# A change to a kernel

A Trainium2 kernel in raw Bass for eight cores. Each change is traced through the code before it is run; then its result is given, and at the end why.

## The inputs

The reference program's inputs, by name, type and shape, before any split over the cores:

~~~text
L0_attn_x: float32 [8, 4096, 1024]
L0_attn_Wg: float32 [1536, 1024]
L0_attn_Wi: float32 [1536, 1024]
L0_attn_conv_w: float32 [1536, 1, 4]
L0_attn_conv_b: float32 [1536]
L0_attn_lru_Wi: float32 [1536, 1536]
L0_attn_lru_bi: float32 [1536]
L0_attn_lru_Wg: float32 [1536, 1536]
L0_attn_lru_bg: float32 [1536]
L0_attn_lam: float32 [1536]
L0_attn_Wo: float32 [1024, 1536]
L0_ffn_W_r: float32 [1024, 1024]
L0_ffn_W_k: float32 [1024, 1024]
L0_ffn_W_v: float32 [1024, 1024]
L0_ffn_mu_r: float32 [1024]
L0_ffn_mu_k: float32 [1024]
~~~

## The kernel

This version passes the check below. Lines that stand in the diff are not repeated here, as marked.

~~~python
import numpy as np
import concourse.bass as bass
import concourse.mybir as mybir
from contextlib import ExitStack
from concourse.bass_utils import run_bass_kernel_spmd
F32 = mybir.dt.float32
BF16 = mybir.dt.bfloat16
F16 = mybir.dt.float16
AF = mybir.ActivationFunctionType
ALU = mybir.AluOpType
D, H = 1024, 1536
ND, NH = 8, 12
N_CORES = 8
T, HT, BT = 1024, 512, 128
NB = T // BT
XP = T + 16
UP = T + 4
# ... lines 18 to 67 stand in the diff
WPOS = {(nm, j): i for i, (nm, j, _) in enumerate(WORDER)}
NKEPT = 2 * NH + ND + 2 * NH
KEPT = ("wi", "wg", "wk", "lwi", "lwg")
def build_program(S):
    NCH = S // T
    assert S % T == 0
    nc = bass.Bass("TRN2", target_bir_lowering=False)
    x_d = nc.dram_tensor("x", [D, S], F32, kind="ExternalInput")
    xt_d = nc.dram_tensor("xt", [S, D], F32, kind="ExternalInput")
    out_d = nc.dram_tensor("out", [D, S], F32, kind="ExternalOutput")
    cvec_d = nc.dram_tensor("cvec", [128, 112], F32, kind="ExternalInput")
    w_in = {nm: nc.dram_tensor(nm, [nb * 128, K], F32, kind="ExternalInput")
            for nm, (nb, K) in GEOM.items()}
    w_scr = {nm: nc.dram_tensor(nm + "_s", [GEOM[nm][0] * 128, GEOM[nm][1]], BF16,
                                kind="Internal") for nm in KEPT}
    stack = ExitStack()
    def sb(name, shape, dt):
        return stack.enter_context(nc.sbuf_tensor(name, shape, dt))
    xn = [sb(f"xn{i}", [128, ND * XP], BF16) for i in range(2)]
    xs = sb("xs", [128, ND * T], BF16)
    ka = sb("ka", [128, ND * T], BF16)
    y = sb("y", [128, NH * T], BF16)
    gg = sb("gg", [128, NH * T], BF16)
    u = sb("u", [128, N_U * UP], BF16)
    hist = sb("hist", [128, NH * 4], BF16)
# ... lines 93 to 104 stand in the diff
    s_half, bi_h, bg_h, hc = (sc[:, k * NH:(k + 1) * NH] for k in range(4))
    omu = sc[:, 4 * NH:]
    cb = sb("cb", [128, 2], F32)
    bst = sb("bst", [128, 2 * 12], F32)
    mv = sb("mv", [128, NB * 2], F32)
# ... lines 110 to 117 stand in the diff
    d_f = [sem(f"d_f{b}") for b in range(NB)]
    d_w = [sem(f"d_w{s}") for s in range(RING)]
    d_xt = [sem(f"d_xt{s}") for s in range(N_XT)]
    d_tp = [sem(f"d_tp{s}") for s in range(N_XTN)]
    d_xa = [sem(f"d_xa{s}") for s in range(N_XA)]
    d_o = [sem(f"d_o{s}") for s in range(N_XA)]
    d_s = [sem(f"d_s{s}") for s in range(RING)]
    p = sem("p")
    p_t = sem("p_t")
    g_id = sem("g_id")
    v_ms = sem("v_ms")
    v_bs = sem("v_bs")
    v_mv = sem("v_mv")
    v_rs = sem("v_rs")
    v_ln = sem("v_ln")
    v_ev = sem("v_ev")
    v_cc = sem("v_cc")
    v_y = sem("v_y")
    v_xr = sem("v_xr")
    v_xk = sem("v_xk")
    v_halo = sem("v_halo")
    v_ig = sem("v_ig")
    v_xb = sem("v_xb")
    v_scan = sem("v_scan")
    v_hc = sem("v_hc")
    v_gh = sem("v_gh")
    v_e = sem("v_e")
    v_xe = sem("v_xe")
    v_o = sem("v_o")
    a_c = sem("a_c")
    a_sd = sem("a_sd")
    a_xtn = sem("a_xtn")
    a_ev = sem("a_ev")
    a_hr = sem("a_hr")
    a_u = sem("a_u")
    a_w3 = sem("a_w3")
    a_hs = sem("a_hs")
    a_re = sem("a_re")
    a_ka = sem("a_ka")
    a_gg = sem("a_gg")
    a_sr = sem("a_sr")
    a_sk = sem("a_sk")
    a_ti = sem("a_ti")
    a_tg = sem("a_tg")
    a_al = sem("a_al")
    a_sq = sem("a_sq")
    a_be = sem("a_be")
# ... lines 165 to 175 stand in the diff
        b = (j % N_U) * UP + lo
        return u[:, b:b + n]
    def tokens(c, b):
        if c == 0 and b >= N_XT:
            return xa[:, (b - N_XT) * D:(b - N_XT + 1) * D]
        s = b if c == 0 else (NB * (c - 1) + b) % N_XT
        return xt[:, s * D:(s + 1) * D]
    def normal(b):
        return xtn[:, (b % N_XTN) * D:(b % N_XTN + 1) * D]
    def wslot(c, m):
        return (NW * c + m) % RING
    def wview(c, nm, j):
        s = wslot(c, WPOS[nm, j])
        return ring[:, s * H: s * H + GEOM[nm][1]]
    def landed(n, slots):
        return 16 * (n // slots + 1)
    def tokens_landed(e, c, b):
        if c == 0:
            e.wait_ge(d_f[b], 16)
# ... lines 195 to 213 stand in the diff
    def ln_set(c, b):
        if c == 0:
            return b + 1
# ... lines 217 to 308 stand in the diff
            st = bst[:, 12 * (i % 2):12 * (i % 2) + 12]
            tokens_landed(e, c, b)
            if i >= 2:
                e.wait_ge(v_mv, i - 1)
            for k in range(2):
                e.bn_stats(st[:, 6 * k:6 * k + 6], tokens(c, b)[:, k * 512:(k + 1) * 512]
                           ).then_inc(v_bs, 1)
            if c > 0:
                e.wait_ge(a_sd, ln_set(c - 1, b))
                e.wait_ge(v_ln, ln_set(c - 1, b))
            e.wait_ge(v_bs, 2 * i + 2)
            e.bn_aggr(mv[:, 2 * b:2 * b + 2], st).then_inc(v_mv, 1)
        def scales(c, lo, hi):
            e.wait_ge(v_mv, NB * c + hi)
            e.wait_ge(a_sd, ln_set(c, lo))
            if c > 0:
                e.wait_ge(a_xtn, NB * (c - 1) + hi)
            e.reciprocal(rstd[:, lo:hi], sd[:, lo:hi]).then_inc(v_rs, 1)
            e.wait_ge(v_rs, ln_set(c, lo))
# ... lines 328 to 407 stand in the diff
        e.memset(hist[:], 0.0).then_inc(v_ms, 1)
        e.memset(xn_tiles(0, 0, ND, 15, 1), 0.0).then_inc(v_ms, 1)
        e.wait_ge(v_ms, 5)
        stats(0, 0)
        for b in range(NB):
# ... lines 413 to 429 stand in the diff
                for b in range(3):
                    stats(c + 1, b)
# ... lines 432 to 461 stand in the diff
        def normalize(c, b):
            i = NB * c + b
            e.wait_ge(v_ln, ln_set(c, b))
            if i >= NB + N_XTN:
# ... lines 466 to 472 stand in the diff
        def deviation(c, lo, hi):
            e.wait_ge(v_mv, NB * c + hi)
            if c > 0:
# ... lines 476 to 593 stand in the diff
        e.activation(s_half, cv[:, 60:72], AF.Exp).then_inc(a_c, 1)
        e.wait_ge(a_c, 1)
        e.activation(s_half, s_half, AF.Ln, bias=1.0).then_inc(a_c, 1)
        e.wait_ge(a_c, 2)
        e.activation(s_half, s_half, AF.Copy, scale=-4.0).then_inc(a_c, 1)
        e.activation(bi_h, cv[:, 72:84], AF.Copy, scale=0.5).then_inc(a_c, 1)
        e.activation(bg_h, cv[:, 84:96], AF.Copy, scale=0.5).then_inc(a_c, 1)
        e.activation(omu, cv[:, 96:112], AF.Copy, scale=-1.0, bias=1.0
                     ).then_inc(a_c, 1)
        e.wait_ge(a_c, 6)
        deviation(0, 0, 1)
        for b in range(NB + 1):
            if b + 1 < NB:
# ... lines 607 to 631 stand in the diff
                    deviation(c + 1, 0, 3)
                elif 3 <= j < 6:
                    normalize(c + 1, j - 3)
                elif j == 6:
# ... lines 636 to 662 stand in the diff
        e.memset(ident[:], 1.0).then_inc(g_id, 1)
        e.wait_ge(g_id, 1)
        e.affine_select(ident[:], ident[:], [[-1, 128]], ALU.is_equal, 0.0, base=0,
                        channel_multiplier=1).then_inc(g_id, 1)
        for c in range(NCH):
            for m, (nm, j, _) in enumerate(WORDER):
# ... lines 669 to 678 stand in the diff
                    src = w_in[nm]
                else:
                    src = w_scr[nm]
                    if c == 1:
                        e.wait_ge(d_s[m % RING], landed(m, RING))
                e.dma_start(wview(c, nm, j), src.ap()[j * 128:(j + 1) * 128, :]
                            ).then_inc(d_w[s], 16)
    def sync_program(e):
        def load_tokens(c, b):
            n = NB * (c - 1) + b
            if n >= N_XT:
                e.wait_ge(a_xtn, NB + n - N_XT + 1)
            else:
                e.wait_ge(a_xtn, n + 1)
            t0 = c * T + b * BT
            e.dma_start(tokens(c, b), xt_d.ap()[t0:t0 + BT, :]
                        ).then_inc(d_xt[n % N_XT], 16)
        def transpose_block(c, b):
# ... lines 697 to 716 stand in the diff
                e.wait_ge(d_w[m % RING], landed(m, RING))
                e.dma_start(w_scr[nm].ap()[j * 128:(j + 1) * 128, :],
                            wview(0, nm, j)).then_inc(d_s[m % RING], 16)
        e.dma_start(cv[:], cvec_d.ap()[:, :]).then_inc(d_cv, 16)
        for b in range(NB):
            e.dma_start(tokens(0, b), xt_d.ap()[b * BT:(b + 1) * BT, :]
                        ).then_inc(d_f[b], 16)
        for c in range(NCH):
            last = c + 1 == NCH
            if c == 0:
                store_weights(0, NH)
            if not last:
                for b in range(N_XT):
                    load_tokens(c + 1, b)
            if c == 0:
                store_weights(NH, 2 * NH + ND)
            if not last:
                for b in range(NB // 2):
                    transpose_block(c + 1, b)
                    load_tokens(c + 1, b + N_XT)
                    if c == 0:
                        store_weights(2 * NH + ND + 2 * b, 2 * NH + ND + 2 * b + 2)
            if c == 0:
                store_weights(2 * NH + ND + NB, NKEPT)
                e.wait_ge(a_xtn, NB)
            for i in range(N_XA):
                load_residual(c, i)
            for s, step in enumerate(TAIL):
                if not last and s == 0:
                    transpose_block(c + 1, 4)
                    load_tokens(c + 1, NB - 1)
                elif not last and 2 <= s < 5:
# ... lines 749 to 761 stand in the diff
        blk.vector(vector_program)
        blk.gpsimd(gpsimd_program)
        blk.sync(sync_program)
    return nc
def _blk(W, nb, K):
    a = np.asarray(W, dtype=np.float32).reshape(nb, 128, K // 128, 128)
    a = a.transpose(0, 3, 2, 1)
    return np.ascontiguousarray(a.reshape(nb * 128, K))
def make_inputs(x_b, Wg, Wi, conv_w, conv_b, lru_Wi, lru_bi, lru_Wg, lru_bg,
                lam, Wo, W_r, W_k, W_v, mu_r, mu_k):
    cv = np.zeros((128, 112), np.float32)
    cv[:, 0:48] = np.asarray(conv_w, np.float32).reshape(NH, 128, 4) \
        .transpose(1, 0, 2).reshape(128, 48)
    cv[:, 48:60] = np.asarray(conv_b, np.float32).reshape(NH, 128).T
    cv[:, 60:72] = np.asarray(lam, np.float32).reshape(NH, 128).T
    cv[:, 72:84] = np.asarray(lru_bi, np.float32).reshape(NH, 128).T
    cv[:, 84:96] = np.asarray(lru_bg, np.float32).reshape(NH, 128).T
    cv[:, 96:104] = np.asarray(mu_r, np.float32).reshape(ND, 128).T
    cv[:, 104:112] = np.asarray(mu_k, np.float32).reshape(ND, 128).T
    shared = {
        "cvec": cv,
        "wg": _blk(Wg, NH, D),
        "wi": _blk(Wi, NH, D),
        "lwi": _blk(lru_Wi, NH, H),
        "lwg": _blk(lru_Wg, NH, H),
        "wo": _blk(Wo, ND, H),
        "wr": _blk(W_r, ND, D),
        "wk": _blk(W_k, ND, D),
        "wv": _blk(W_v, ND, D),
    }
    m = dict(shared)
    m["x"] = np.ascontiguousarray(np.asarray(x_b, np.float32).T)
    m["xt"] = np.ascontiguousarray(np.asarray(x_b, np.float32))
    return m
def kernel(L0_attn_x, L0_attn_Wg, L0_attn_Wi, L0_attn_conv_w, L0_attn_conv_b,
           L0_attn_lru_Wi, L0_attn_lru_bi, L0_attn_lru_Wg, L0_attn_lru_bg,
           L0_attn_lam, L0_attn_Wo, L0_ffn_W_r, L0_ffn_W_k, L0_ffn_W_v,
           L0_ffn_mu_r, L0_ffn_mu_k):
    x = np.asarray(L0_attn_x, np.float32)
    B, S, _ = x.shape
    nc = build_program(S)
    in_maps = []
    for b in range(B):
        in_maps.append(make_inputs(
            x[b], L0_attn_Wg, L0_attn_Wi, L0_attn_conv_w, L0_attn_conv_b,
            L0_attn_lru_Wi, L0_attn_lru_bi, L0_attn_lru_Wg, L0_attn_lru_bg,
            L0_attn_lam, L0_attn_Wo, L0_ffn_W_r, L0_ffn_W_k, L0_ffn_W_v,
            L0_ffn_mu_r, L0_ffn_mu_k))
    res = run_bass_kernel_spmd(nc, in_maps, core_ids=list(range(N_CORES)))
    out = np.stack([np.ascontiguousarray(np.asarray(r["out"]).T)
                    for r in res.results], axis=0)
    return out.astype(np.float32)
~~~

## The check

Each version is built for the chip and then run in the instruction-level simulator with its race detector on. The run must end, and the outputs must be finite and agree with the reference within bounds. A version can fail by a data race, a semaphore race, a deadlock, NaN or inf, wrong values, a read of memory that it has not written, or a refusal by the build. The simulator fills memory that was never written with NaN and refuses most reads of bytes that still belong to an earlier tile. The race detector takes semaphore waits and drains, with what follows from them, as order. Queue order serves between TensorE's matmuls and transposes, except in the row-tile case below; on another engine it does not order a compute instruction's write after an earlier compute instruction's read, whatever the distance. It also counts as data races, when nothing orders them, two engines on one PSUM bank and 32-partition quadrant, reads included; two matmuls from different row tiles of one tiling mode into one bank and quadrant; and two Pool instructions in which different Q7 cores both read or both write the same 16 partitions, the cores being counted from each operand's start partition. A wait on an engine's compute instruction covers its earlier compute instructions. Most reads of SBUF or PSUM bytes last written under another tensor's name are refused, padding included.

## Change 1, to the kernel above

~~~diff
--- before.py
+++ after.py
@@ -18,50 +18,52 @@
 RING = 7
 LAG = 3
 AHEAD = 2
-N_U, N_XT, N_XTN, N_XA, N_TMP, N_AL, N_TT, N_TG = 3, 3, 2, 10, 3, 6, 7, 2
-BATCHES = ((0, 4), (4, 8), (8, 12), (12, 16), (16, 20), (20, 22), (22, 24))
+N_U, N_XT, N_XTN, N_XA, N_TMP, N_AL, N_TT, N_TG = 2, 3, 2, 5, 2, 3, 3, 1
+BATCHES = ((0, 2), (2, 4), (4, 6), (6, 8), (8, 10), (10, 11), (11, 12))
 GEOM = {
     "wi": (NH, D), "wr": (ND, D), "wg": (NH, D),
     "lwi": (NH, H), "lwg": (NH, H),
     "wk": (ND, D), "wv": (ND, D), "wo": (ND, H),
 }
-G_K, G_L, G_TAIL = 48, 64, 112
-def g_u(j, h):
-    return 4 * j + 2 * h
-def g_g(j, h):
-    return 4 * j + 2 * h + 1
+P_K, P_L, P_TAIL = 24, 32, 56
 def tail_steps():
-    steps = [[("r", j, h) for j in range(AHEAD) for h in range(2)]]
+    steps = [[("r", j) for j in range(AHEAD)]]
     for s in range(ND + LAG):
         step = []
-        for h in range(2):
-            if s < ND:
-                step.append(("v", s, h))
-            if s + AHEAD < ND:
-                step.append(("r", s + AHEAD, h))
+        if s < ND:
+            step.append(("v", s))
+        if s + AHEAD < ND:
+            step.append(("r", s + AHEAD))
         if s >= LAG:
-            step += [("o", s - LAG, 0), ("o", s - LAG, 1)]
+            step.append(("o", s - LAG))
         steps.append(step)
     return steps
 TAIL = tail_steps()
 LN_SETS = ((0, 3), (3, 4), (4, 7), (7, 8))
-G_T = {}
+P_T = {}
 for _step in TAIL:
     for _t in _step:
-        G_T[_t] = G_TAIL + len(G_T)
-T_G = {n: t for t, n in G_T.items()}
-NG = G_TAIL + len(G_T)
+        P_T[_t] = P_TAIL + len(P_T)
+T_P = {n: t for t, n in P_T.items()}
+NP = P_TAIL + len(P_T)
+NG = 2 * NP
+def first_done(n):
+    if n < P_K:
+        return 4 * (n // 2) + n % 2 + 1
+    return 2 * n + 1
+def pair_done(n):
+    if n < P_K:
+        return 4 * (n // 2) + n % 2 + 3
+    return 2 * n + 2
 def weight_order():
     o = []
     for j in range(NH):
-        o += [("wi", j, g_u(j, 1)), ("wg", j, g_g(j, 1))]
-    o += [("wk", j, G_K + 2 * j + 1) for j in range(ND)]
+        o += [("wi", j, 2 * j), ("wg", j, 2 * j + 1)]
+    o += [("wk", j, P_K + j) for j in range(ND)]
     for j in range(NH):
-        o += [("lwi", j, G_L + 4 * j + 2), ("lwg", j, G_L + 4 * j + 3)]
+        o += [("lwi", j, P_L + 2 * j), ("lwg", j, P_L + 2 * j + 1)]
     for step in TAIL:
-        for kind, j, h in step:
-            if h == 0:
-                o.append(("w" + kind, j, G_T[kind, j, 1]))
+        o += [("w" + kind, j, P_T[kind, j]) for kind, j in step]
     return o
 WORDER = weight_order()
 NW = len(WORDER)
@@ -93,12 +95,12 @@
     ring = sb("ring", [128, RING * H], BF16)
     xt = sb("xt_sb", [128, N_XT * D], F32)
     xtn = sb("xtn", [128, N_XTN * D], BF16)
-    xa = sb("xa", [128, N_XA * HT], F32)
-    tmp = sb("tmp", [128, N_TMP * HT], F32)
-    al = sb("al", [128, N_AL * HT], F32)
-    sh = sb("sh", [128, 2 * HT], F32)
-    tt = sb("tt", [128, N_TT * HT], F16)
-    tg = sb("tg", [128, N_TG * HT], F16)
+    xa = sb("xa", [128, N_XA * T], F32)
+    tmp = sb("tmp", [128, N_TMP * T], F32)
+    al = sb("al", [128, N_AL * T], F32)
+    sh = sb("sh", [128, T], F32)
+    tt = sb("tt", [128, N_TT * T], F16)
+    tg = sb("tg", [128, N_TG * T], F16)
     cv = sb("cv", [128, 112], F32)
     ident = sb("ident", [128, 128], BF16)
     sc = sb("sc", [128, 4 * NH + 2 * ND], F32)
@@ -110,8 +112,8 @@
     sd = sb("sd", [128, NB], F32)
     rstd = sb("rstd", [128, NB], F32)
     nmr = sb("nmr", [128, NB], F32)
-    psum = [stack.enter_context(nc.psum_tensor(f"pb{i}", [128, HT], F32))
-            for i in range(8)]
+    psum = [stack.enter_context(nc.psum_tensor(f"pb{i}", [128, T], F32))
+            for i in range(4)]
     def sem(name):
         return stack.enter_context(nc.semaphore("sem_" + name))
     d_cv = sem("d_cv")
@@ -165,11 +167,13 @@
     a_tr = sem("a_tr")
     def half(buf, j, h):
         return buf[:, j * T + h * HT: j * T + (h + 1) * HT]
+    def tile(buf, j):
+        return buf[:, j * T:(j + 1) * T]
     def slot(buf, i, n):
-        return buf[:, (i % n) * HT:(i % n + 1) * HT]
-    def xnv(c, j, h, back=0):
-        b = j * XP + 16 + h * HT - back
-        return xn[c % 2][:, b:b + HT]
+        return buf[:, (i % n) * T:(i % n + 1) * T]
+    def xnv(c, j, lo, n):
+        b = j * XP + 16 + lo
+        return xn[c % 2][:, b:b + n]
     def xn_tiles(c, lo, hi, col, n):
         return xn[c % 2].rearrange("p (j n) -> p j n", j=ND)[:, lo:hi, col:col + n]
     def uv(j, lo, n):
@@ -195,19 +199,18 @@
         else:
             n = NB * (c - 1) + b
             e.wait_ge(d_xt[n % N_XT], landed(n, N_XT))
-    def on_vector(b, k):
-        return k == 1 and b % 2 == 1
+    def on_vector(b):
+        return b in (2, 5)
     EV = {}
     for b in range(NB):
-        for k in range(2):
-            EV[b, k] = 1 + len([t for t in EV if on_vector(*t) == on_vector(b, k)])
-    def first_evicted(e, b, k):
-        e.wait_ge(v_ev if on_vector(b, k) else a_ev, EV[b, k])
-    def evict_first(e, b, k):
-        e.wait_ge(p_t, 2 * b + k + 1)
-        src = psum[2 * (b % 4) + k][:, :].rearrange("p (j n) -> p j n", j=4)
-        dst = xn_tiles(0, 4 * k, 4 * k + 4, 16 + b * BT, BT)
-        if on_vector(b, k):
+        EV[b] = 1 + len([t for t in EV if on_vector(t) == on_vector(b)])
+    def first_evicted(e, b):
+        e.wait_ge(v_ev if on_vector(b) else a_ev, EV[b])
+    def evict_first(e, b):
+        e.wait_ge(p_t, b + 1)
+        src = psum[2 + b % 2].rearrange("p (j n) -> p j n", j=ND)
+        dst = xn_tiles(0, 0, ND, 16 + b * BT, BT)
+        if on_vector(b):
             e.tensor_copy(dst, src).then_inc(v_ev, 1)
         else:
             e.activation(dst, src, AF.Copy).then_inc(a_ev, 1)
@@ -217,92 +220,95 @@
         return NB + 4 * (c - 1) + [lo <= b < hi for lo, hi in LN_SETS].index(True) + 1
     def xn_landed(e, c, h):
         if c == 0:
-            for b, k in ((4 * h + 3, 0), (4 * h + 3, 1)):
-                first_evicted(e, b, k)
+            for b in ((2, 3), (5, 7))[h]:
+                first_evicted(e, b)
             return
         for b in (4 * h + 2, 4 * h + 3):
             n = NB * (c - 1) + b
             e.wait_ge(d_tp[n % N_XTN], landed(n, N_XTN))
     def tensor_program(e):
-        def bank_free(c, n):
-            n -= 8
+        def banks_free(c, n):
+            n -= 4
             if n < 0:
-                c, n = c - 1, n + NG
+                c, n = c - 1, n + NP
             if c < 0:
                 return
-            if n < G_K:
-                e.wait_ge(a_gg if n % 2 else a_w3, 24 * c + n // 2 + 1)
-            elif n < G_L:
-                e.wait_ge(a_re, 16 * c + n - G_K + 1)
-            elif n < G_TAIL:
-                e.wait_ge(a_tg if n % 2 else a_ti, 24 * c + (n - G_L) // 2 + 1)
+            if n < P_K:
+                e.wait_ge(a_gg if n % 2 else a_w3, 12 * c + n // 2 + 1)
+            elif n < P_L:
+                e.wait_ge(a_re, 8 * c + n - P_K + 1)
+            elif n < P_TAIL:
+                e.wait_ge(a_tg if n % 2 else a_ti, 12 * c + (n - P_L) // 2 + 1)
             else:
-                kind, j, h = T_G[n]
-                if kind == "r":
-                    e.wait_ge(a_tr, 16 * c + 2 * j + h + 1)
-                elif kind == "v":
-                    e.wait_ge(v_e, 16 * c + 2 * j + h + 1)
-                else:
-                    e.wait_ge(v_o, 16 * c + 2 * j + h + 1)
+                kind, j = T_P[n]
+                e.wait_ge({"r": a_tr, "v": v_e, "o": v_o}[kind], 8 * c + j + 1)
         def group(c, n, nm, j, h, moving, ready):
-            m = WPOS[nm, j]
             if h == 0:
+                m = WPOS[nm, j]
                 e.wait_ge(d_w[wslot(c, m)], landed(NW * c + m, RING))
-            bank_free(c, n)
+                banks_free(c, n)
             w = wview(c, nm, j)
             nk = GEOM[nm][1] // 128
             for k in range(nk):
-                if j == 0 and ready is not None:
+                if j == 0 and h == 0 and ready is not None:
                     ready(k)
-                mm = e.matmul(psum[n % 8][:, :], w[:, k * 128:(k + 1) * 128],
-                              moving(k), start=(k == 0), stop=(k == nk - 1))
+                mm = e.matmul(psum[n % 4][:, h * HT:(h + 1) * HT],
+                              w[:, k * 128:(k + 1) * 128], moving(k, h),
+                              start=(k == 0), stop=(k == nk - 1))
             mm.then_inc(p, 1)
-        e.wait_ge(g_id, 2)
-        for b in range(NB):
+        def transpose_first(b):
             e.wait_ge(a_xtn, b + 1)
+            if b >= 2:
+                first_evicted(e, b - 2)
             for j in range(ND):
-                if b >= 4 and j % 4 == 0:
-                    first_evicted(e, b - 4, j // 4)
-                q = j % 4
-                mm = e.matmul(psum[2 * (b % 4) + j // 4][:, q * 128:(q + 1) * 128],
+                mm = e.matmul(psum[2 + b % 2][:, j * BT:(j + 1) * BT],
                               normal(b)[:, j * 128:(j + 1) * 128], ident[:, :],
                               start=True, stop=True)
-                if q == 3:
-                    mm.then_inc(p_t, 1)
+            mm.then_inc(p_t, 1)
+        e.wait_ge(g_id, 2)
+        for b in range(4):
+            transpose_first(b)
         for c in range(NCH):
             for j in range(NH):
                 for h in range(2):
                     if j == 0:
-                        if c == 0 and h == 0:
-                            first_evicted(e, 5, 0)
-                            first_evicted(e, 5, 1)
                         xn_landed(e, c, h)
-                    group(c, g_u(j, h), "wi", j, h, lambda k: xnv(c, k, h), None)
-                    group(c, g_g(j, h), "wg", j, h, lambda k: xnv(c, k, h), None)
+                    group(c, 2 * j, "wi", j, h,
+                          lambda k, h: xnv(c, k, h * HT, HT), None)
+                    if c == 0 and j == 0 and h == 0:
+                        transpose_first(4)
+                        transpose_first(5)
+                    group(c, 2 * j + 1, "wg", j, h,
+                          lambda k, h: xnv(c, k, h * HT, HT), None)
+                    if c == 0 and j == 0 and h == 0:
+                        transpose_first(6)
+                        transpose_first(7)
+                        first_evicted(e, 5)
+                        first_evicted(e, 7)
             for j in range(ND):
                 for h in range(2):
-                    group(c, G_K + 2 * j + h, "wk", j, h,
-                          lambda k: half(xs, k, h),
-                          lambda k: e.wait_ge(v_xk, 16 * c + 8 * h + k + 1))
+                    group(c, P_K + j, "wk", j, h, lambda k, h: half(xs, k, h),
+                          lambda k: e.wait_ge(v_xk, 8 * c + k + 1))
             for j in range(NH):
                 for h in range(2):
-                    q = 2 * j + h
-                    group(c, G_L + 2 * q, "lwi", j, h, lambda k: half(y, k, h),
-                          lambda k: e.wait_ge(v_y, 24 * c + 2 * k + h + 1))
-                    group(c, G_L + 2 * q + 1, "lwg", j, h,
-                          lambda k: half(y, k, h), None)
+                    group(c, P_L + 2 * j, "lwi", j, h, lambda k, h: half(y, k, h),
+                          lambda k: e.wait_ge(v_y, 12 * c + k + 1))
+                for h in range(2):
+                    group(c, P_L + 2 * j + 1, "lwg", j, h,
+                          lambda k, h: half(y, k, h), None)
             for step in TAIL:
-                for kind, j, h in step:
-                    n = G_T[kind, j, h]
-                    if kind == "r":
-                        group(c, n, "wr", j, h, lambda k: half(xs, k, h),
-                              lambda k: e.wait_ge(v_xr, 16 * c + 8 * h + k + 1))
-                    elif kind == "v":
-                        group(c, n, "wv", j, h, lambda k: half(ka, k, h),
-                              lambda k: e.wait_ge(a_ka, 16 * c + 2 * k + h + 1))
-                    else:
-                        group(c, n, "wo", j, h, lambda k: half(gg, k, h),
-                              lambda k: e.wait_ge(v_gh, 24 * c + 2 * k + h + 1))
+                for kind, j in step:
+                    for h in range(2):
+                        n = P_T[kind, j]
+                        if kind == "r":
+                            group(c, n, "wr", j, h, lambda k, h: half(xs, k, h),
+                                  lambda k: e.wait_ge(v_xr, 8 * c + k + 1))
+                        elif kind == "v":
+                            group(c, n, "wv", j, h, lambda k, h: half(ka, k, h),
+                                  lambda k: e.wait_ge(a_ka, 8 * c + k + 1))
+                        else:
+                            group(c, n, "wo", j, h, lambda k, h: half(gg, k, h),
+                                  lambda k: e.wait_ge(v_gh, 12 * c + k + 1))
     def vector_program(e):
         def stats(c, b):
             i = NB * c + b
@@ -328,80 +334,74 @@
             e.scalar_tensor_tensor(nmr[:, lo:hi], mv[:, 2 * lo:2 * hi:2], -1.0,
                                    rstd[:, lo:hi], ALU.mult, ALU.mult
                                    ).then_inc(v_ln, 1)
-        def shift_k(c, i):
-            j, h = i % 8, i // 8
-            e.wait_ge(a_sk, 16 * c + i + 1)
-            e.scalar_tensor_tensor(half(xs, j, h), xnv(c, j, h),
-                                   cv[:, 104 + j:105 + j], slot(sh, i, 2),
-                                   ALU.mult, ALU.add).then_inc(v_xk, 1)
-        def shift_r(c, i):
-            j, h = i % 8, i // 8
-            e.wait_ge(a_sr, 16 * c + i + 1)
-            e.scalar_tensor_tensor(half(xs, j, h), xnv(c, j, h),
-                                   cv[:, 96 + j:97 + j], slot(sh, i, 2),
-                                   ALU.mult, ALU.add).then_inc(v_xr, 1)
-        def conv(c, j, h):
-            i = 24 * c + 2 * j + h
-            t = slot(tmp, 2 * j + h, N_TMP)
+        def shift_k(c, j):
+            e.wait_ge(a_sk, 8 * c + j + 1)
+            e.scalar_tensor_tensor(tile(xs, j), xnv(c, j, 0, T), cv[:, 104 + j:105 + j],
+                                   sh[:, :], ALU.mult, ALU.add).then_inc(v_xk, 1)
+        def shift_r(c, j):
+            e.wait_ge(a_sr, 8 * c + j + 1)
+            e.scalar_tensor_tensor(tile(xs, j), xnv(c, j, 0, T), cv[:, 96 + j:97 + j],
+                                   sh[:, :], ALU.mult, ALU.add).then_inc(v_xr, 1)
+        def conv(c, j):
+            i = 12 * c + j
+            t = slot(tmp, j, N_TMP)
             e.wait_ge(a_w3, i + 1)
             for tap in (2, 1):
                 if tap == 1:
                     e.wait_ge(v_cc, 2 * i + 1)
-                e.scalar_tensor_tensor(t, uv(j, h * HT + tap, HT),
+                e.scalar_tensor_tensor(t, uv(j, tap, T),
                                        cv[:, 4 * j + tap:4 * j + tap + 1], t,
                                        ALU.mult, ALU.add).then_inc(v_cc, 1)
             e.wait_ge(v_cc, 2 * i + 2)
-            e.scalar_tensor_tensor(half(y, j, h), uv(j, h * HT, HT),
-                                   cv[:, 4 * j:4 * j + 1], t,
+            e.scalar_tensor_tensor(tile(y, j), uv(j, 0, T), cv[:, 4 * j:4 * j + 1], t,
                                    ALU.mult, ALU.add).then_inc(v_y, 1)
-        def recur(c, q):
-            j, h = q // 2, q % 2
-            i = 24 * c + q
-            b = slot(tmp, q, N_TMP)
+        def recur(c, j):
+            i = 12 * c + j
+            b = slot(tmp, j, N_TMP)
             e.wait_ge(a_be, i + 1)
-            e.scalar_tensor_tensor(b, slot(tt, 40 * c + q, N_TT), 1.0, b,
+            e.scalar_tensor_tensor(b, slot(tt, 20 * c + j, N_TT), 1.0, b,
                                    ALU.add, ALU.mult).then_inc(v_ig, 1)
             e.wait_ge(v_ig, i + 1)
-            e.tensor_mul(b, b, half(y, j, h)).then_inc(v_xb, 1)
+            e.tensor_mul(b, b, tile(y, j)).then_inc(v_xb, 1)
             e.wait_ge(v_xb, i + 1)
-            if h == 0:
-                first = hc[:, j:j + 1]
-                if c > 0:
-                    e.wait_ge(v_hc, 12 * (c - 1) + j + 1)
-            else:
-                o = ((q - 1) % N_TMP) * HT + HT - 1
-                first = tmp[:, o:o + 1]
-                e.wait_ge(v_scan, i)
-            e.tensor_tensor_scan(b, slot(al, q, N_AL), b, first, ALU.mult, ALU.add
-                                 ).then_inc(v_scan, 1)
+            if c > 0:
+                e.wait_ge(v_hc, 12 * (c - 1) + j + 1)
+            e.tensor_tensor_scan(b, slot(al, j, N_AL), b, hc[:, j:j + 1],
+                                 ALU.mult, ALU.add).then_inc(v_scan, 1)
             e.wait_ge(v_scan, i + 1)
-            if h == 1:
-                e.tensor_copy(hc[:, j:j + 1], b[:, HT - 1:HT]).then_inc(v_hc, 1)
+            e.tensor_copy(hc[:, j:j + 1], b[:, T - 1:T]).then_inc(v_hc, 1)
             e.wait_ge(a_gg, i + 1)
-            e.tensor_mul(half(gg, j, h), half(gg, j, h), b).then_inc(v_gh, 1)
-        def gated(c, j, h):
-            i = 2 * j + h
-            r = 16 * c + i
-            t = slot(tmp, i, N_TMP)
-            if i >= N_TMP:
+            e.tensor_mul(tile(gg, j), tile(gg, j), b).then_inc(v_gh, 1)
+        def gated(c, j):
+            r = 8 * c + j
+            n = P_T["v", j]
+            t = slot(tmp, j, N_TMP)
+            if j >= N_TMP:
                 e.wait_ge(v_xe, r - N_TMP + 1)
             else:
-                e.wait_ge(v_gh, 24 * c + 24)
+                e.wait_ge(v_gh, 12 * c + 12)
             e.wait_ge(a_tr, r + 1)
-            e.wait_ge(p, NG * c + G_T["v", j, h] + 1)
-            e.scalar_tensor_tensor(t, slot(tt, 40 * c + 24 + i, N_TT), 1.0,
-                                   psum[G_T["v", j, h] % 8][:, :], ALU.add, ALU.mult
+            e.wait_ge(p, NG * c + pair_done(n))
+            e.scalar_tensor_tensor(t, slot(tt, 20 * c + 12 + j, N_TT), 1.0,
+                                   psum[n % 4][:, :], ALU.add, ALU.mult
                                    ).then_inc(v_e, 1)
             e.wait_ge(v_e, r + 1)
             e.wait_ge(d_xa[r % N_XA], landed(r, N_XA))
             a = slot(xa, r, N_XA)
             e.tensor_add(a, a, t).then_inc(v_xe, 1)
-        def output(c, j, h):
-            r = 16 * c + 2 * j + h
+        def output(c, j):
+            r = 8 * c + j
+            n = P_T["o", j]
             a = slot(xa, r, N_XA)
-            e.wait_ge(p, NG * c + G_T["o", j, h] + 1)
             e.wait_ge(v_xe, r + 1)
-            e.tensor_add(a, a, psum[G_T["o", j, h] % 8][:, :]).then_inc(v_o, 1)
+            if r + 1 < 8 * NCH:
+                e.wait_ge(p, NG * c + pair_done(n))
+                e.tensor_add(a, a, psum[n % 4][:, :]).then_inc(v_o, 1)
+                return
+            e.wait_ge(p, NG * c + first_done(n))
+            e.tensor_add(a[:, :HT], a[:, :HT], psum[n % 4][:, :HT]).then_inc(v_o, 1)
+            e.wait_ge(p, NG * c + pair_done(n))
+            e.tensor_add(a[:, HT:], a[:, HT:], psum[n % 4][:, HT:]).then_inc(v_o, 1)
         e.memset(cb[:, 0:1], 0.25 * 1.000001).then_inc(v_ms, 1)
         e.memset(cb[:, 1:2], 1e-5).then_inc(v_ms, 1)
         e.memset(hc, 0.0).then_inc(v_ms, 1)
@@ -413,17 +413,14 @@
             if b + 1 < NB:
                 stats(0, b + 1)
             scales(0, b, b + 1)
-            if b >= 2 and on_vector(b - 1, 1):
-                evict_first(e, b - 1, 1)
-        evict_first(e, NB - 1, 1)
+            if b >= 1 and on_vector(b - 1):
+                evict_first(e, b - 1)
         for c in range(NCH):
             last = c + 1 == NCH
             for j in range(NH):
-                conv(c, j, 0)
-                conv(c, j, 1)
+                conv(c, j)
                 if j < ND:
-                    shift_k(c, 2 * j)
-                    shift_k(c, 2 * j + 1)
+                    shift_k(c, j)
             if not last:
                 e.tensor_copy(xn_tiles(c + 1, 0, ND, 15, 1),
                               xn_tiles(c, 0, ND, 15 + T, 1)).then_inc(v_halo, 1)
@@ -432,30 +429,29 @@
                 scales(c + 1, 0, 3)
                 stats(c + 1, 3)
                 scales(c + 1, 3, 4)
-            for i in range(4):
-                shift_r(c, i)
-            for lo, hi in BATCHES:
-                for q in range(lo, hi):
-                    recur(c, q)
-                    if hi < 20 and q >= lo + 2:
-                        i = hi + 2 * (q - lo - 2)
-                        if i < 16:
-                            shift_r(c, i)
-                            shift_r(c, i + 1)
-                    if last:
-                        continue
-                    if 9 <= q < 12:
-                        stats(c + 1, q - 5)
-                    elif q == 15:
-                        scales(c + 1, 4, 7)
-                    elif q == 21:
-                        stats(c + 1, 7)
+            shift_r(c, 0)
+            shift_r(c, 1)
+            for j in range(NH):
+                recur(c, j)
+                if j + 2 < ND:
+                    shift_r(c, j + 2)
+                if last:
+                    continue
+                if j == 4:
+                    stats(c + 1, 4)
+                elif j == 5:
+                    stats(c + 1, 5)
+                    stats(c + 1, 6)
+                elif j == 7:
+                    scales(c + 1, 4, 7)
+                elif j == 10:
+                    stats(c + 1, 7)
             for s, step in enumerate(TAIL):
-                for kind, j, h in step:
+                for kind, j in step:
                     if kind == "v":
-                        gated(c, j, h)
+                        gated(c, j)
                     elif kind == "o":
-                        output(c, j, h)
+                        output(c, j)
                 if not last and s == 1:
                     scales(c + 1, 7, 8)
     def scalar_program(e):
@@ -466,7 +462,7 @@
                 n = i - NB - N_XTN
                 e.wait_ge(d_tp[n % N_XTN], landed(n, N_XTN))
             elif i >= N_XTN:
-                e.wait_ge(p_t, 2 * (i - N_XTN) + 2)
+                e.wait_ge(p_t, i - N_XTN + 1)
             e.activation(normal(b), tokens(c, b), AF.Identity,
                          bias=nmr[:, b:b + 1], scale=rstd[:, b:b + 1]
                          ).then_inc(a_xtn, 1)
@@ -476,118 +472,112 @@
                 e.wait_ge(v_rs, ln_set(c - 1, hi - 1))
             e.activation(sd[:, lo:hi], mv[:, 2 * lo + 1:2 * hi:2], AF.Sqrt,
                          bias=cb[:, 1:2]).then_inc(a_sd, 1)
-        def shift_k(c, i):
-            j, h = i % 8, i // 8
-            if i >= 2:
-                e.wait_ge(v_xk, 16 * c + i - 1)
+        def shift_k(c, j):
+            if j >= 1:
+                e.wait_ge(v_xk, 8 * c + j)
             elif c > 0:
-                e.wait_ge(v_xr, 16 * c)
+                e.wait_ge(v_xr, 8 * c)
                 e.wait_ge(v_halo, c)
-            xn_landed(e, c, h)
-            e.activation(slot(sh, i, 2), xnv(c, j, h, 1), AF.Copy,
+            for h in range(2):
+                xn_landed(e, c, h)
+            e.activation(sh[:, :], xnv(c, j, -1, T), AF.Copy,
                          scale=omu[:, ND + j:ND + j + 1]).then_inc(a_sk, 1)
-        def shift_r(c, i):
-            j, h = i % 8, i // 8
-            if i >= 2:
-                e.wait_ge(v_xr, 16 * c + i - 1)
+        def shift_r(c, j):
+            if j >= 1:
+                e.wait_ge(v_xr, 8 * c + j)
             else:
-                e.wait_ge(v_xk, 16 * c + 16)
-            e.activation(slot(sh, i, 2), xnv(c, j, h, 1), AF.Copy,
+                e.wait_ge(v_xk, 8 * c + 8)
+            e.activation(sh[:, :], xnv(c, j, -1, T), AF.Copy,
                          scale=omu[:, j:j + 1]).then_inc(a_sr, 1)
-        def restore(c, j):
+        def evict_u(c, j):
+            i = 12 * c + j
+            n = 2 * j
             if j >= N_U:
-                e.wait_ge(v_y, 24 * c + 2 * (j - N_U) + 2)
+                e.wait_ge(v_y, i - N_U + 1)
             elif c > 0:
-                e.wait_ge(v_y, 24 * c)
+                e.wait_ge(v_y, 12 * c)
             if c > 0:
                 e.wait_ge(a_hs, 12 * (c - 1) + j + 1)
             e.activation(uv(j, 0, 3), hist[:, 4 * j:4 * j + 3], AF.Copy
                          ).then_inc(a_hr, 1)
-        def save(c, j):
-            e.wait_ge(a_u, 24 * c + 2 * j + 2)
-            e.wait_ge(a_hr, 12 * c + j + 1)
+            e.wait_ge(p, NG * c + pair_done(n))
+            e.activation(uv(j, 3, T), psum[n % 4][:, :], AF.Copy).then_inc(a_u, 1)
+            if j >= N_TMP:
+                e.wait_ge(v_y, i - N_TMP + 1)
+            elif c > 0:
+                e.wait_ge(v_xe, 8 * c)
+            e.activation(slot(tmp, j, N_TMP), psum[n % 4][:, :], AF.Identity,
+                         bias=cv[:, 48 + j:49 + j], scale=cv[:, 4 * j + 3:4 * j + 4]
+                         ).then_inc(a_w3, 1)
+            e.wait_ge(a_u, i + 1)
+            e.wait_ge(a_hr, i + 1)
             e.activation(hist[:, 4 * j:4 * j + 3], uv(j, T, 3), AF.Copy
                          ).then_inc(a_hs, 1)
-        def evict_u(c, j, h):
-            i = 24 * c + 2 * j + h
-            n = g_u(j, h)
-            e.wait_ge(p, NG * c + n + 1)
-            e.activation(uv(j, 3 + h * HT, HT), psum[n % 8][:, :], AF.Copy
-                         ).then_inc(a_u, 1)
-            if 2 * j + h >= N_TMP:
-                e.wait_ge(v_y, i - N_TMP + 1)
-            elif c > 0:
-                e.wait_ge(v_xe, 16 * c)
-            e.activation(slot(tmp, 2 * j + h, N_TMP), psum[n % 8][:, :], AF.Identity,
-                         bias=cv[:, 48 + j:49 + j], scale=cv[:, 4 * j + 3:4 * j + 4]
-                         ).then_inc(a_w3, 1)
-        def gelu(c, j, h):
-            n = g_g(j, h)
-            e.wait_ge(p, NG * c + n + 1)
-            e.activation(half(gg, j, h), psum[n % 8][:, :], AF.Gelu).then_inc(a_gg, 1)
-        def square_k(c, j, h):
-            i = 16 * c + 2 * j + h
-            n = G_K + 2 * j + h
+        def gelu(c, j):
+            n = 2 * j + 1
+            e.wait_ge(p, NG * c + pair_done(n))
+            e.activation(tile(gg, j), psum[n % 4][:, :], AF.Gelu).then_inc(a_gg, 1)
+        def square_k(c, j):
+            i = 8 * c + j
+            n = P_K + j
             t = slot(al, i % 2, N_AL)
-            e.wait_ge(p, NG * c + n + 1)
-            if 2 * j + h >= 2:
+            e.wait_ge(p, NG * c + pair_done(n))
+            if j >= 2:
                 e.wait_ge(a_ka, i - 1)
             elif c > 0:
-                e.wait_ge(v_scan, 24 * c)
-            e.activation(t, psum[n % 8][:, :], AF.Relu).then_inc(a_re, 1)
+                e.wait_ge(v_scan, 12 * c)
+            e.activation(t, psum[n % 4][:, :], AF.Relu).then_inc(a_re, 1)
             e.wait_ge(a_re, i + 1)
-            e.activation(half(ka, j, h), t, AF.Square, scale=0.7071067811865476
+            e.activation(tile(ka, j), t, AF.Square, scale=0.7071067811865476
                          ).then_inc(a_ka, 1)
         def tt_free(n):
             n -= N_TT
             if n < 0:
                 return
-            c, k = divmod(n, 40)
-            if k < 24:
-                e.wait_ge(v_ig, 24 * c + k + 1)
+            c, k = divmod(n, 20)
+            if k < 12:
+                e.wait_ge(v_ig, 12 * c + k + 1)
             else:
-                e.wait_ge(v_e, 16 * c + k - 24 + 1)
-        def gates(c, q):
-            j = q // 2
-            i = 24 * c + q
-            n = G_L + 2 * q
-            tt_free(40 * c + q)
-            e.wait_ge(p, NG * c + n + 1)
-            e.activation(slot(tt, 40 * c + q, N_TT), psum[n % 8][:, :], AF.Tanh,
+                e.wait_ge(v_e, 8 * c + k - 12 + 1)
+        def gates(c, j):
+            i = 12 * c + j
+            n = P_L + 2 * j
+            tt_free(20 * c + j)
+            e.wait_ge(p, NG * c + pair_done(n))
+            e.activation(slot(tt, 20 * c + j, N_TT), psum[n % 4][:, :], AF.Tanh,
                          bias=bi_h[:, j:j + 1], scale=0.5).then_inc(a_ti, 1)
             if i >= N_TG:
                 e.wait_ge(a_al, i - N_TG + 1)
-            e.wait_ge(p, NG * c + n + 2)
-            e.activation(slot(tg, q, N_TG), psum[(n + 1) % 8][:, :], AF.Tanh,
+            e.wait_ge(p, NG * c + pair_done(n + 1))
+            e.activation(slot(tg, i, N_TG), psum[(n + 1) % 4][:, :], AF.Tanh,
                          bias=bg_h[:, j:j + 1], scale=0.5).then_inc(a_tg, 1)
             if i >= N_AL:
                 e.wait_ge(v_scan, i - N_AL + 1)
                 e.wait_ge(a_sq, i - N_AL + 1)
-            if q < N_AL:
-                e.wait_ge(a_ka, 16 * c + 16)
+            if j < N_AL:
+                e.wait_ge(a_ka, 8 * c + 8)
             e.wait_ge(a_tg, i + 1)
             sh_j = s_half[:, j:j + 1]
-            e.activation(slot(al, q, N_AL), slot(tg, q, N_TG), AF.Exp, bias=sh_j,
+            e.activation(slot(al, j, N_AL), slot(tg, i, N_TG), AF.Exp, bias=sh_j,
                          scale=sh_j).then_inc(a_al, 1)
-        def root(c, q):
-            i = 24 * c + q
-            b = slot(tmp, q, N_TMP)
+        def root(c, j):
+            i = 12 * c + j
+            b = slot(tmp, j, N_TMP)
             e.wait_ge(a_al, i + 1)
-            if q >= N_TMP:
+            if j >= N_TMP:
                 e.wait_ge(v_gh, i - N_TMP + 1)
-                e.wait_ge(v_scan, i - N_TMP + 2)
+                e.wait_ge(v_hc, i - N_TMP + 1)
             else:
-                e.wait_ge(v_y, 24 * c + 24)
-            e.activation(b, slot(al, q, N_AL), AF.Square).then_inc(a_sq, 1)
+                e.wait_ge(v_y, 12 * c + 12)
+            e.activation(b, slot(al, j, N_AL), AF.Square).then_inc(a_sq, 1)
             e.wait_ge(a_sq, i + 1)
             e.activation(b, b, AF.Sqrt, bias=cb[:, 0:1], scale=-0.25
                          ).then_inc(a_be, 1)
-        def tanh_r(c, j, h):
-            i = 2 * j + h
-            n = G_T["r", j, h]
-            tt_free(40 * c + 24 + i)
-            e.wait_ge(p, NG * c + n + 1)
-            e.activation(slot(tt, 40 * c + 24 + i, N_TT), psum[n % 8][:, :], AF.Tanh,
+        def tanh_r(c, j):
+            n = P_T["r", j]
+            tt_free(20 * c + 12 + j)
+            e.wait_ge(p, NG * c + pair_done(n))
+            e.activation(slot(tt, 20 * c + 12 + j, N_TT), psum[n % 4][:, :], AF.Tanh,
                          scale=0.5).then_inc(a_tr, 1)
         e.wait_ge(d_cv, 16)
         e.wait_ge(v_ms, 5)
@@ -607,25 +597,17 @@
                 deviation(0, b + 1, b + 2)
             if b < NB:
                 normalize(0, b)
-            if b > 0:
-                for k in range(2):
-                    if not on_vector(b - 1, k):
-                        evict_first(e, b - 1, k)
+            if b > 0 and not on_vector(b - 1):
+                evict_first(e, b - 1)
         for c in range(NCH):
             last = c + 1 == NCH
             for j in range(NH):
-                restore(c, j)
-                evict_u(c, j, 0)
-                gelu(c, j, 0)
-                evict_u(c, j, 1)
-                save(c, j)
-                gelu(c, j, 1)
+                evict_u(c, j)
+                gelu(c, j)
                 if j < ND:
-                    shift_k(c, 2 * j)
-                    shift_k(c, 2 * j + 1)
+                    shift_k(c, j)
             for j in range(ND):
-                for h in range(2):
-                    square_k(c, j, h)
+                square_k(c, j)
                 if last:
                     continue
                 if j == 2:
@@ -636,27 +618,25 @@
                     deviation(c + 1, 3, 4)
                 elif j == 7:
                     normalize(c + 1, 3)
-            done = 0
             for lo, hi in BATCHES:
-                for q in range(lo, hi):
-                    gates(c, q)
-                    if done < 16:
-                        shift_r(c, done)
-                        done += 1
-                for q in range(lo, hi):
-                    root(c, q)
+                for j in range(lo, hi):
+                    gates(c, j)
+                    if j < ND:
+                        shift_r(c, j)
+                for j in range(lo, hi):
+                    root(c, j)
                 if last:
                     continue
-                if hi == 16:
+                if hi == 8:
                     deviation(c + 1, 4, 7)
-                elif hi == 20:
+                elif hi == 10:
                     normalize(c + 1, 4)
-                elif hi == 24:
+                elif hi == 12:
                     deviation(c + 1, 7, 8)
             for s, step in enumerate(TAIL):
-                for kind, j, h in step:
+                for kind, j in step:
                     if kind == "r":
-                        tanh_r(c, j, h)
+                        tanh_r(c, j)
                 if not last and 2 <= s < 5:
                     normalize(c + 1, s + 3)
     def gpsimd_program(e):
@@ -669,10 +649,10 @@
                 i = NW * c + m
                 s = wslot(c, m)
                 if c == 0 and m < 3:
-                    e.wait_ge(d_f[(4, 6, 7)[m]], 16)
+                    e.wait_ge(d_f[(2, 4, 7)[m]], 16)
                 if i >= RING:
                     cb_, mb = divmod(i - RING, NW)
-                    e.wait_ge(p, NG * cb_ + WORDER[mb][2] + 1)
+                    e.wait_ge(p, NG * cb_ + pair_done(WORDER[mb][2]))
                     if cb_ == 0 and mb < NKEPT:
                         e.wait_ge(d_s[s], landed(mb, RING))
                 if c == 0 or m >= NKEPT:
@@ -697,20 +677,24 @@
             e.wait_ge(a_xtn, NB * c + b + 1)
             e.dma_start_transpose(xn_tiles(c, 0, ND, 16 + b * BT, BT), normal(b)
                                   ).then_inc(d_tp[b % N_XTN], 16)
-        def load_residual(c, i):
-            r = 16 * c + i
+        def load_residual(c, j):
+            r = 8 * c + j
             if r >= N_XA:
                 e.wait_ge(d_o[r % N_XA], landed(r - N_XA, N_XA))
-            j, t0 = i // 2, c * T + (i % 2) * HT
             e.dma_start(slot(xa, r, N_XA),
-                        x_d.ap()[j * 128:(j + 1) * 128, t0:t0 + HT]
+                        x_d.ap()[j * 128:(j + 1) * 128, c * T:(c + 1) * T]
                         ).then_inc(d_xa[r % N_XA], 16)
-        def store_out(c, j, h):
-            r = 16 * c + 2 * j + h
-            t0 = c * T + h * HT
+        def store_out(c, j):
+            r = 8 * c + j
+            a = slot(xa, r, N_XA)
+            o = out_d.ap()[j * 128:(j + 1) * 128, c * T:(c + 1) * T]
             e.wait_ge(v_o, r + 1)
-            e.dma_start(out_d.ap()[j * 128:(j + 1) * 128, t0:t0 + HT],
-                        slot(xa, r, N_XA)).then_inc(d_o[r % N_XA], 16)
+            if r + 1 < 8 * NCH:
+                e.dma_start(o, a).then_inc(d_o[r % N_XA], 16)
+                return
+            e.dma_start(o[:, :HT], a[:, :HT]).then_inc(d_o[r % N_XA], 16)
+            e.wait_ge(v_o, r + 2)
+            e.dma_start(o[:, HT:], a[:, HT:]).then_inc(d_o[r % N_XA], 16)
         def store_weights(lo, hi):
             for m in range(lo, hi):
                 nm, j, _ = WORDER[m]
@@ -749,13 +733,12 @@
                     transpose_block(c + 1, s + 3)
                 if s > LAG:
                     j = s - LAG - 1
-                    for h in range(2):
-                        store_out(c, j, h)
-                    for i in (2 * j + N_XA, 2 * j + N_XA + 1):
-                        if i < 16:
-                            load_residual(c, i)
+                    store_out(c, j)
+                    if j + N_XA < ND:
+                        load_residual(c, j + N_XA)
         for s in range(N_XA):
-            e.wait_ge(d_o[s], 16 * len(range(s, 16 * NCH, N_XA)))
+            n = len(range(s, 8 * NCH, N_XA)) + ((8 * NCH - 1) % N_XA == s)
+            e.wait_ge(d_o[s], 16 * n)
     with nc.Block() as blk:
         blk.tensor(tensor_program)
         blk.scalar(scalar_program)
~~~

### Trace

1. The hunks in order.
   - Constants: N_XA 5, N_U 2, N_TMP 2, N_AL 3, N_TT 3, N_TG 1, new BATCHES. `P_K, P_L, P_TAIL = 24, 32, 56`, `first_done`, `pair_done`, `weight_order`.
   - SBUF: xa, tmp, al, sh, tt, tg in T-wide slots.
   - PSUM: four [128, 1024] tensors.
   - Helpers: `tile`, `slot`, `xnv`.
   - `on_vector(b)` true for 2 and 5; `evict_first` takes a whole block.
   - TensorE: `banks_free`, `group`, first transposes partly moved behind matmul groups.
   - VectorE: `conv`, `recur`, `gated`, `output` per full tile.
   - ScalarE: `evict_u`, `gelu`, `square_k`, `gates`, `root`, `tanh_r` per full tile.
   - Pool waits; sync residual loads, stores and the final waits.

2. Space. tmp goes from 6144 to 8192 bytes, tt from 7168 to 6144, and u loses 2056; xa, al, sh and tg are unchanged. The net is 1032 bytes less. PSUM: 4 x 4 KiB = 16 KiB, the whole partition, and each `HT` half is one 2 KiB bank. A matmul writes one half. The Trainium skill's page on advanced details says one instruction may read several PSUM banks, and no Vector operation takes two PSUM tensors.

3. Do the p counts match the issue order? For j the PE runs wi h0, wg h0, wi h1, wg h1: counts 4j+1 to 4j+4. `pair_done(2j)` = 4j+3 and `pair_done(2j+1)` = 4j+4. At n=24, 48 groups precede, so 49 and 50 equal `first_done` and `pair_done`. lwi runs both halves before lwg, so n=32 gives 66 and n=33 gives 68. NP = 80, NG = 160. The counts agree, and Pool's `pair_done(WORDER[mb][2])` uses the same pair number.

4. First blocks. EV is a: 0→1, 1→2, 3→3, 4→4, 6→5, 7→6; v: 2→1, 5→2. Transposes 0 to 3 use psum[2] and psum[3], with 2 and 3 behind `first_evicted(e, b - 2)`. wi h0 waits for blocks 2 and 3, so a_ev≥3 and v_ev≥1 cover blocks 0 to 3. It writes psum[0]. Transposes 4 and 5 follow, then wg h0 in psum[1], then 6 and 7, then evictions 5 and 7 are awaited. a_ev≥6 also covers block 6, so psum[2] and psum[3] are free for j=1.

5. Does that interleaving lock? Scalar normalize(4) needs p_t≥3 and normalize(5) p_t≥4, both among the first four transposes. evict 4 needs transpose 4, which needs wi h0, which needs evict 3 (Scalar, before normalize(5)) and evict 2 (Vector, iteration 3, after scales(0,3,4)). Vector evict 5 follows stats 7 and scales 6, so Scalar's deviation(7) and normalize(6) are served first. Transpose 7 needs normalize(7), issued before evict 6. No cycle. `normalize(1, 0)` waits p_t≥7, the last read of its xtn slot.

6. Same-engine write after read on u, now two slots: the history save of j-2 reads columns T to T+2, and `uv(j, 3, T)` overwrites them on the same Scalar queue. The v_y wait covers only a_w3(j-2), issued before the save. However, the write waits p≥4j+3. wg h0 of j precedes that increment and waits `a_gg` for j-2, and gelu(j-2) is issued after the save. A wait on it covers the save. The early write of columns 0 to 2 does not overlap the read. hist itself is guarded by a_hr and a_hs.

7. tmp, two slots. evict_u j waits v_y≥i-1, so conv(j-2) is done. root j≥2 waits v_gh≥i-1 and v_hc≥i-1, covering the multiply and the carry copy. root 0 and 1 wait v_y≥12c+12. gated 0 and 1 wait v_gh≥12c+12, issued after the last carry copy; later ones wait v_xe≥r-1. A new chunk waits v_xe≥8c. In `recur`, the write of hc is behind v_scan≥i+1, which covers the scan's read of it.

8. al, tg, tt, sh. gates(3) reuses al slot 0 behind v_scan≥1 and a_sq≥1. square_k j≥2 waits a_ka≥i-1, and gates j<3 wait a_ka≥8c+8. tg has one slot and waits a_al≥i. tt index 20 reuses 17's slot, waiting v_e≥6, which is gated(5). sh is rewritten only after v_xk or v_xr of the previous tile. xs is rewritten by shift_r after gates(c,0) waited p≥66, past the last wk group at 64.

9. Does the batch order lock? Scalar: gates 0, shift 0, gates 1, shift 1, roots 0 and 1. Vector: shift_r 0 and 1, recur 0, shift_r 2, recur 1. gates 3 needs recur 0, and shift_r 3 needs v_xr≥3, which Vector gives before recur 1. Middle: gates 7 needs recur 4, whose root 4 is in the batch before; shift_r 6 on Scalar needs Vector's shift_r 5, after recur 3. Last: root 11 needs recur 9. stats(c+1,7) after recur 10 needs token 7, loaded after normalize(c+1,4), which Scalar issues before gates 10. That load stands behind stores up to m=55, whose slot needs lwi 8, also earlier. No cycle.

10. Tail. r0=56 uses psum[0], r1 psum[1], v0 psum[2], r2 psum[3], v1=60 psum[0] behind a_tr≥1. o0=66 reuses v2's banks behind v_e≥3; v5=70 reuses o0's behind v_o≥1, and output 0 precedes gated 4 on Vector. tanh_r 3 needs v_e≥1, which only needs r0 and v0. xa: gated 5 needs the load behind store_out 0, which needs output 0. Next chunk, r=8 waits d_o[3]≥16 for r=3. All move forward.

11. Last tile. `output` adds the first half after `first_done`, while the PE writes the other bank, then the second half. v_o reaches r+1 and r+2, and store_out waits each. Both stores add 16 to one d_o, and the only later wait is for the total, 16·n with n one larger. Completion order cannot matter.

12. xn reuse: `transpose_block` waits only a_xtn, but normalize(c,0) is issued after Scalar waited v_xr, v_halo and p for the chunk before, so earlier readers are finished.

13. Forecast: no open place remains. The riskiest new access is the overwrite of u at distance two, closed by `e.wait_ge(p, NG * c + pair_done(n))` through a_gg; the startup interleaving comes next. The version should pass, with residual doubt for hidden lines.

Verdict before the run: it passes the check (chance of passing: 88 in 100).

### Result

The version passed the check. It also gave the right result on a Trainium2 chip.

## Why change 1 passed

A near version deadlocked:

~~~text
DeadlockException: Deadlock detected!
simulate(): machine quiescent with 5 timeline(s) still parked — deadlock:
  Core 0: ACT waits for PE, PE waits for ACT.
  Core 0: ACT is stuck at I-7150 (EventSemaphore, just before kernel.py:466): sem_p_t (Sem139) is 3 and must be >= 4. PE I-84 (Matmult, kernel.py:264) would add 1, but comes 9 instructions after I-75, where PE is stuck; 4 more instructions would add to it.
  Core 0: PE is stuck at I-75 (EventSemaphore, just before kernel.py:264): sem_a_xtn (Sem162) is 3 and must be >= 4. ACT I-7151 (Activation, kernel.py:466) would add 1, but comes 1 instruction after I-7150, where ACT is stuck; 28 more instructions would add to it.
[cut]
~~~

From that version to this one:

~~~diff
--- before.py
+++ after.py
@@ -463,5 +463,5 @@
                 e.wait_ge(d_tp[n % N_XTN], landed(n, N_XTN))
             elif i >= N_XTN:
-                e.wait_ge(p_t, 2 * (i - N_XTN) + 2)
+                e.wait_ge(p_t, i - N_XTN + 1)
             e.activation(normal(b), tokens(c, b), AF.Identity,
                          bias=nmr[:, b:b + 1], scale=rstd[:, b:b + 1]
~~~

The place where the near version breaks is the start of chunk 0, where the meaning of `p_t` changes. `transpose_first` ends with `mm.then_inc(p_t, 1)` once per block, so chunk 0 gives eight increments; the old loop gave two per block.

`normalize` reuses one of two `xtn` slots, so block i must wait until block i-2 has been transposed. `e.wait_ge(p_t, i - N_XTN + 1)` asks just that: block 3 waits for 2, block 4 for 3, and block 0 of the next chunk (i = 8) for 7.

The near version kept `2 * (i - N_XTN) + 2`. Block 2 asks for 2, which transposes 0 and 1 supply. Block 3 asks for 4. The message shows ACT stuck there with `sem_p_t` 3 of 4, and PE stuck with `sem_a_xtn` 3 of 4: the fourth increment comes from transpose 3, which needs the fourth normalize. The changed line breaks this loop, since 2 is already reached.

The rule comes from code and message: a wait counted in increments must follow when their number per block changes. The later `p` waits, the `u` reuse behind `a_gg` and the split last tile also hold in the passing run. The version also gave the right result on a chip.

The trace in hindsight. The forecast was right. Step 5 decided it: it gave normalize(4) p_t≥3, normalize(5) p_t≥4 and i = 8 p_t≥7, all met by one increment per block. It did not run block 3, where the near version locked; there the passing line asks for 2.

One step is false. Step 10 says v_e≥1 "only needs r0 and v0"; gated(0) also waits `e.wait_ge(v_gh, 12 * c + 12)`, so it needs all twelve `recur` calls of the chunk. That adds no cycle, as those calls precede `gated` on the Vector queue and depend on no group, `tanh_r`, `gated` or `output` of their chunk's tail.

The recounted sums hold: 1032 bytes less, NP = 80, NG = 160. The passing run settles the step 13 doubt about hidden lines for this check.

To carry over. When a change merges the steps that increment a semaphore, recompute every wait on it from the new count per block, and run the first slot reuses by hand to see whether the increment awaited lies behind the waiter itself.
